# Eleven-phase attention, MLP, prototype and expert-mixture stack over eight blocks

A Trainium2 kernel in raw Bass, and a series of changes to it. Each change is traced through the code, then its result is given.

The kernel runs eleven phases (attention with heads, MLPs, a prototype lookup, and a routed set of experts) over eight blocks held in `X`. Each engine but the sync engine runs the same `phases` loop: at each `step` it works on one block, finishes the previous block (`tail`) and prepares the next one (`prep`). The tensor engine writes products and transposes into the eight banks of `PS`, the scalar and vector engines read them back into buffers that often have two halves, and the Pool engine does part of the normalisation. Order between engines comes from semaphores, most of them wrapped in `Event`, where `count(p, b, k)` gives the value reached after `k` increments of block `b` in phase `p`. The sync engine stores each block after `x_final` counts it.

## The inputs

The reference program's inputs, by name, type and shape:

~~~text
x: float32 [8, 128, 128]
cond_1024: float32 [8, 128]
ctx_1024: float32 [8, 77, 128]
mask_BxS2_bf0: bool [8, 77]
mask_BxS2_bf1: bool [8, 77]
mask_SxS_bk0: bool [128, 128]
L0_xcond_ada_w: float32 [128, 768]
L0_xcond_ada_b: float32 [768]
L0_xcond_qkv_w: float32 [128, 384]
L0_xcond_qkv_b: float32 [384]
L0_xcond_sa_proj_w: float32 [128, 128]
L0_xcond_sa_proj_b: float32 [128]
L0_xcond_q_w: float32 [128, 128]
L0_xcond_q_b: float32 [128]
L0_xcond_kv_w: float32 [128, 256]
L0_xcond_kv_b: float32 [256]
L0_xcond_ca_proj_w: float32 [128, 128]
L0_xcond_ca_proj_b: float32 [128]
L0_xcond_fc1_w: float32 [128, 512]
L0_xcond_fc1_b: float32 [512]
L0_xcond_fc2_w: float32 [512, 128]
L0_xcond_fc2_b: float32 [128]
L1_xcond_w_ada: float32 [128, 1152]
L1_xcond_b_ada: float32 [1152]
L1_xcond_w_qkv: float32 [128, 384]
L1_xcond_b_qkv: float32 [384]
L1_xcond_w_so: float32 [128, 128]
L1_xcond_b_so: float32 [128]
L1_xcond_w_q: float32 [128, 128]
L1_xcond_b_q: float32 [128]
L1_xcond_w_kv: float32 [128, 256]
L1_xcond_b_kv: float32 [256]
L1_xcond_w_co: float32 [128, 128]
L1_xcond_b_co: float32 [128]
L1_xcond_w_m1: float32 [128, 1024]
L1_xcond_b_m1: float32 [1024]
L1_xcond_w_m2: float32 [512, 128]
L1_xcond_b_m2: float32 [128]
L2_xcond_adaLN_W: float32 [128, 1152]
L2_xcond_adaLN_b: float32 [1152]
L2_xcond_norm1_w: float32 [128]
L2_xcond_qkv_W: float32 [128, 384]
L2_xcond_attn_out_W: float32 [128, 128]
L2_xcond_normc_w: float32 [128]
L2_xcond_cq_W: float32 [128, 128]
L2_xcond_ck_W: float32 [128, 128]
L2_xcond_cv_W: float32 [128, 128]
L2_xcond_co_W: float32 [128, 128]
L2_xcond_norm2_w: float32 [128]
L2_xcond_mlp_W1: float32 [128, 512]
L2_xcond_mlp_b1: float32 [512]
L2_xcond_mlp_W2: float32 [512, 128]
L2_xcond_mlp_b2: float32 [128]
L3_xcond_ln_gamma: float32 [128]
L3_xcond_ln_beta: float32 [128]
L3_xcond_Wq: float32 [128, 128]
L3_xcond_Wk: float32 [128, 128]
L3_xcond_Wv: float32 [128, 128]
L3_xcond_router_W: float32 [384, 3]
L3_xcond_router_b: float32 [3]
L3_xcond_e_w1: float32 [3, 384, 256]
L3_xcond_e_b1: float32 [3, 256]
L3_xcond_e_w2: float32 [3, 256, 128]
L3_xcond_e_b2: float32 [3, 128]
L3_xcond_gate_w1: float32 [384, 128]
L3_xcond_gate_b1: float32 [128]
L3_xcond_gate_w2: float32 [128, 128]
L3_xcond_gate_b2: float32 [128]
L3_xcond_out_w: float32 [128, 128]
L3_xcond_out_b: float32 [128]
~~~

## The kernel

This version passes the check below. Parts that the changes do not touch are left out, as marked.

~~~python
from contextlib import ExitStack
import numpy as np
import concourse.bass as bass
from concourse import mybir
P = 128
NB = 8
H, HD = 16, 8
NC = 77
CH = 4
NCH = H // CH
TOPK = 16
HID = 4
NE = 3
NEG = -float(2 ** 100)
REPLACED = -3.0e38
SCALE = float(HD) ** -0.5
SCALE3 = float(P) ** -0.5
SELF, CROSS, TOP, ROPE, GELU, GLU, GELUT, PROTO, EXPERTS = (
    "self", "cross", "top", "rope", "gelu", "glu", "gelut", "proto", "experts")
PHASES = [SELF, CROSS, GELU, SELF, TOP, GLU, ROPE, CROSS, GELUT, PROTO, EXPERTS]
LAYER = [0, 0, 0, 1, 1, 1, 2, 2, 2, 3, 3]
HEADS = (SELF, CROSS, TOP, ROPE)
MLPS = (GELU, GLU, GELUT)
CTX = (CROSS, TOP, PROTO)
EPS = [1e-6, 1e-6, 1e-5, 1e-5]
WEIGHTS = [
# ... lines 27 to 32 left out
WCOL, WSIZE = [], []
# ... lines 34 to 40 left out
VECTORS = [("ada", 0, 6), ("qkv", 0, 3), ("so", 0, 1), ("q", 0, 1), ("kv", 0, 2), ("co", 0, 1), ("m1", 0, 4),
# ... lines 42 to 50 left out
NVEC = _at
C_ID, C_HEAD, C_COS, C_SIN, C_WIN, NCONST = 0, 128, 144, 272, 400, 528
def kinds(**rates):
    out = {}
    for names, rate in rates.items():
        for k in {"heads": HEADS, "mlps": MLPS, "ctx": CTX}.get(names, (names,)):
            out[k] = out.get(k, 0) + rate
    return out
class Event:
    def __init__(self, sem, rates):
        self.sem, self.rates, self.base = sem, rates, [0]
        for kind in PHASES:
            self.base.append(self.base[-1] + NB * rates.get(kind, 0))
    def count(self, p, b, k):
        return self.base[p] + self.rates[PHASES[p]] * b + k
    def all_of(self, p):
        return self.base[p + 1]
def wait(eng, event, count):
    if isinstance(count, int) and count <= 0:
        return
    eng.wait_ge(event.sem, count)
def wait_apart(eng, event, count, fulfilled):
    wait(eng, event, count)
    eng.wait_ge(*fulfilled)
def build(nc, x, ctx_t, cond_t, vec, consts, rows, key_mask0, key_mask2, self_mask, w_dram, out):
    fp32, bf16, u8 = mybir.dt.float32, mybir.dt.bfloat16, mybir.dt.uint8
    ALU, ACT, AX = mybir.AluOpType, mybir.ActivationFunctionType, mybir.AxisListType
    ctx = ExitStack()
    with ctx:
        def sb(name, shape, dt=fp32):
            return ctx.enter_context(nc.sbuf_tensor(name, shape, dt))
        def sem(name):
            return ctx.enter_context(nc.semaphore(name))
        def event(name, **rates):
            return Event(sem(name), kinds(**rates))
        X = sb("X", [P, NB, P])
        CT = sb("CT", [P, NB, NC])
        condT = sb("condT", [P, NB])
        silu_cond = sb("silu_cond", [P, NB])
        VEC = sb("VEC", [P, NVEC])
        CONST = sb("CONST", [P, NCONST])
        W = [sb(f"W{l}", [P, WSIZE[l]]) for l in range(4)]
        rope_w = sb("rope_w", [P, 2, P])
        ident_b = sb("ident_b", [P, P], bf16)
        window_b = sb("window_b", [P, P], bf16)
# ... lines 96 to 100 left out
        PRM = sb("PRM", [P, 10, 4, NB])
# ... lines 102 to 110 left out
        XN = sb("XN", [P, 2, P])
        HT = sb("HT", [P, 2, P])
        CS = sb("CS", [P, 2, NC])
        QK = sb("QK", [P, 2, 2, P])
        rope_prod = sb("rope_prod", [P, 2, 2, P])
        V = sb("V", [P, 2, H, 32])
        KM = sb("KM", [P, 2, H, P])
        MX = sb("MX", [P, 2, CH])
        D = sb("D", [P, 2, CH, P])
        E = sb("E", [P, 2, CH, P])
        PT = sb("PT", [P, 2, CH, P])
# ... lines 122 to 127 left out
        OT = sb("OT", [P, NCH, P])
        rsum = sb("rsum", [P, H])
        ON = sb("ON", [P, P])
        ONT = sb("ONT", [P, P])
        Y = sb("Y", [P, P])
        G = sb("G", [P, 2, HID, P])
        SG = sb("SG", [P, 2, HID, P])
        NX = sb("NX", [P, NB, P])
        EV = sb("EV", [P, NB, P])
        V3 = sb("V3", [P, 2, P])
        sum3 = sb("sum3", [P, 2, 2])
        LG = sb("LG", [NE, P])
        LGT = sb("LGT", [P, NB, NE])
        PR = sb("PR", [P, NB, NE])
        rt = sb("rt", [P, 4, NB])
        HE = sb("HE", [P, 2, 7, P])
        YB = sb("YB", [P, 4, P])
        TH = sb("TH", [P, P])
        RT = sb("RT", [P, P])
        R3 = sb("R3", [P, P])
        PS = ctx.enter_context(nc.psum_tensor("PS", [P, 8, 512], fp32))
        BS, BT, BO, BA, BB, BC = 0, 2, 4, 5, 6, 7
        ident = CONST[:, C_ID:C_ID + P]
        def w(l, name, at=0, n=P):
            c = WCOL[l][name] + at
            return W[l][:, c:c + n]
        def vcol(l, name, j=0, rows=P):
            c = VCOL[l, name] + j
            return VEC[0:rows, c:c + 1]
        def bank(i, a, b, rows=P):
            return PS[0:rows, i, a:b]
# ... lines 159 to 169 left out
        v_proj = event("v_proj", heads=1, proto=1)
        v_ready = event("v_ready", heads=1, proto=1)
        qk_proj = event("qk_proj", heads=1, proto=1)
        qk_ready = event("qk_ready", self=1, cross=1, top=1, proto=1)
        rope_mults = event("rope_mults", rope=1)
        rope_ready = event("rope_ready", rope=1)
        km_ready = event("km_ready", heads=NCH)
        s_done = event("s_done", heads=NCH)
        max_done = event("max_done", self=NCH, cross=NCH, rope=NCH)
        sub_done = event("sub_done", self=NCH, cross=NCH, rope=NCH)
# ... lines 180 to 187 left out
        exp_done = event("exp_done", self=NCH, cross=NCH, rope=NCH)
        t_done = event("t_done", heads=NCH)
        pt_ready = event("pt_ready", heads=NCH)
        pv_done = event("pv_done", heads=NCH)
        oT_copied = event("oT_copied", heads=1)
        otr_done = event("otr_done", heads=1)
        rsum_ready = event("rsum_ready", heads=1)
        on_ready = event("on_ready", heads=1)
        onT_done = event("onT_done", heads=1)
        onT_ready = event("onT_ready", heads=1)
        y_done = event("y_done", heads=1, mlps=1)
        y_gated = event("y_gated", heads=1, mlps=1)
        yT_done = event("yT_done", heads=1, mlps=1)
        x_updated = event("x_updated", heads=1, mlps=1)
        fc1_done = event("fc1_done", mlps=1)
        act_done = event("act_done", mlps=1)
        glu_ready = event("glu_ready", glu=1)
        ps_done = event("ps_done", proto=1)
        pmax_done = event("pmax_done", proto=1)
        psub_done = event("psub_done", proto=1)
        pexp_done = event("pexp_done", proto=1)
        prec_done = event("prec_done", proto=1)
        pw_ready = event("pw_ready", proto=1)
        pwT_done = event("pwT_done", proto=1)
        pwT_ready = event("pwT_ready", proto=1)
        ev_done = event("ev_done", proto=1)
        ev_ready = event("ev_ready", proto=1)
        lg_done = event("lg_done", proto=1)
        lg_ready = event("lg_ready", proto=1)
        lgT_done = event("lgT_done", proto=1)
        lgT_ready = event("lgT_ready", proto=1)
        router_done = sem("router_done")
        router_exp = sem("router_exp")
        eh_done = event("eh_done", experts=1)
        eh_ready = event("eh_ready", experts=1)
        ey_done = event("ey_done", experts=1)
        eb_ready = event("eb_ready", experts=1)
        tanh_ready = event("tanh_ready", experts=1)
        mix_done = event("mix_done", experts=3)
        rT_done = event("rT_done", experts=1)
        rT_ready = event("rT_ready", experts=1)
        r_done = event("r_done", experts=1)
        delta_done = event("delta_done", experts=2)
        x_final = event("x_final", experts=1)
        stored = sem("stored")
        here = (loaded["small"], 48)
        def nk(kind):
            return NC if kind in CTX else P
        def hidden_banks(kind, par):
            if kind in (GLU, EXPERTS):
                return (BS, BS + 1) if par == 0 else (BT, BT + 1)
            return (BS + par,)
        def s_free(eng, p, b, c):
            kind = PHASES[p]
            ev = exp1_done if kind == TOP else sub_done
            if isinstance(b, int) and b == 0 and c < 2:
                banks_left(eng, p)
            else:
                wait(eng, ev, ev.count(p, b, c - 1))
        def banks_left(eng, p):
            if p == 0:
                return
            before = PHASES[p - 1]
            if before in (SELF, CROSS, ROPE):
                wait(eng, sub_done, sub_done.all_of(p - 1))
            if before == TOP:
                wait(eng, exp1_done, exp1_done.all_of(p - 1))
            if before in MLPS:
                ev = glu_ready if before == GLU else act_done
                wait(eng, ev, ev.all_of(p - 1))
            if before == PROTO:
                wait(eng, psub_done, psub_done.all_of(p - 1))
        block = ctx.enter_context(nc.Block())
        def run(step, setup):
# ... lines 262 to 268 left out
        def phases(fori, step, layer_setup, prep_only, tail_only):
            layer_setup(0)
            prep_only(0, 0, 0)
            last = len(PHASES) - 1
            for p in range(last + 1):
                step(p, 0, 0, (p - 1, NB - 1) if p else None, (p, 1))
                with fori(0, 3) as i:
                    for side in range(2):
                        b = 2 * i + (1 + side)
                        par = (1 + side) % 2
                        step(p, b, par, (p, b - 1), (p, b + 1))
                if p < last and LAYER[p + 1] != LAYER[p]:
                    layer_setup(LAYER[p + 1])
                step(p, NB - 1, 1, (p, NB - 2), (p + 1, 0) if p < last else None)
            tail_only(last, NB - 1, 1)
        @block.sync
        def _(sp):
            sp.dma_start(VEC[:, :], vec).then_inc(loaded["small"], 16)
            sp.dma_start(CONST[:, :], consts).then_inc(loaded["small"], 16)
            sp.dma_start(condT[:, :], cond_t).then_inc(loaded["small"], 16)
            sp.dma_start(CT[:, :, :], ctx_t).then_inc(loaded["x"], 16)
            sp.dma_start(W[1][:, :], w_dram[1]).then_inc(loaded["w1"], 16)
            sp.dma_start(W[3][:, :], w_dram[3]).then_inc(loaded["w3"], 16)
            p = len(PHASES) - 1
            with sp.Fori(0, NB) as b:
                sp.wait_ge(x_final.sem, x_final.count(p, b, 1))
                sp.dma_start(out[b, :, :], X[:, b, :]).then_inc(stored, 16)
            sp.wait_ge(stored, 16 * NB)
        @block.gpsimd
        def _(pool):
            pool.memset(minus_half[:, :], -0.5).then_inc(consts_ready, 1)
            def layer_setup(l):
                pass
            def norm(p, b, par):
                wait(pool, stats_done, stats_done.count(p, b, 2))
                pool.tensor_scalar(var_eps[:, par:par + 1], mean_var[:, par, 1:2], EPS[LAYER[p]], None,
                                   ALU.add).then_inc(rstd_done.sem, 1)
                wait(pool, rstd_done, rstd_done.count(p, b, 1))
                pool.tensor_tensor(rstd[:, par:par + 1], var_eps[:, par:par + 1], minus_half[:, :],
                                   ALU.pow).then_inc(rstd_done.sem, 1)
            def context(p, b, par):
                if not (isinstance(b, int) and b < 2):
                    wait(pool, qk_proj, qk_proj.count(p, b, -1))
                pool.tensor_copy(CS[:, par, :], CT[:, b, :]).then_inc(ctx_ready.sem, 1)
# ... lines 313 to 325 left out
            def rotate(p, b, par):
                wait(pool, rope_mults, rope_mults.count(p, b, 1))
                pool.tensor_tensor(QK[:, par, :, :], rope_prod[:, 0, :, :], rope_prod[:, 1, :, :],
                                   ALU.add).then_inc(rope_ready.sem, 1)
# ... lines 330 to 339 left out
            def prep_only(p, b, par):
                pool.wait_ge(loaded["small"], 48)
                norm(p, b, par)
                for c in range(NCH):
                    mask_heads(p, b, par, c)
            def step(p, b, par, tail, prep):
                top_main = PHASES[p] == TOP
                pk = PHASES[prep[0]] if prep else None
                if tail and PHASES[tail[0]] == TOP:
                    select(*tail, 3)
                if pk in CTX:
                    context(*prep, 1 - par)
                if pk and pk != EXPERTS:
                    norm(*prep, 1 - par)
                if top_main:
# ... lines 355 to 365 left out
                    mask_heads(*prep, 1 - par, 3)
            def tail_only(p, b, par):
                pass
            pool.dma_start(W[2][:, :], w_dram[2]).then_inc(loaded["w2"], 16)
            pool.dma_start(rows_bc[:, :], rows.partition_broadcast(P)).then_inc(loaded["rows"], 16)
            pool.wait_ge(loaded["x"], 32)
            phases(pool.Fori, step, layer_setup, prep_only, tail_only)
        @block.scalar
        def _(act):
            act.dma_start(X[:, :, :], x).then_inc(loaded["x"], 16)
            act.dma_start(W[0][:, :], w_dram[0]).then_inc(loaded["w0"], 16)
            act.dma_start(key_mask_u[:, 0, :], key_mask0).then_inc(loaded["masks"], 16)
            act.dma_start(key_mask_u[:, 1, :], key_mask2).then_inc(loaded["masks"], 16)
            act.dma_start(self_mask_u[:, :], self_mask).then_inc(loaded["masks"], 16)
            act.wait_ge(loaded["small"], 48)
            act.activation(silu_cond[:, :], condT[:, :], ACT.Silu).then_inc(silu_ready, 1)
            def layer_setup(l):
                act.wait_ge(params_ready, SETUP_DONE[l])
            def modulate(p, b, par):
                wait(act, xnT_done, xnT_done.count(p, b, 1))
                col = b if p < 9 else 0
                dst = HT[:, par, :] if PHASES[p] != PROTO else NX[:, b, :]
                act.activation(dst, bank(BA, 384, 512), ACT.Identity, scale=PRM[:, p, 0, col:col + 1] if isinstance(col, int) else PRM[:, p, 0, bass.ds(col, 1)],
                               bias=PRM[:, p, 1, col:col + 1] if isinstance(col, int) else PRM[:, p, 1, bass.ds(col, 1)]).then_inc(h_ready.sem, 1)
            def copy_qk(p, b, par):
                kind, l, n = PHASES[p], LAYER[p], nk(PHASES[p])
                if kind == ROPE:
                    return
                wait(act, qk_proj, qk_proj.count(p, b, 1))
                if kind == SELF:
                    act.activation(QK[:, par, 0, :], bank(BA, 128, 256), ACT.Identity, bias=vcol(l, "qkv", 0))
                    act.activation(QK[:, par, 1, :], bank(BA, 256, 384), ACT.Identity,
                                   bias=vcol(l, "qkv", 1)).then_inc(qk_ready.sem, 1)
                elif l in (0, 1):
                    act.activation(QK[:, par, 0, :], bank(BA, 128, 256), ACT.Identity, bias=vcol(l, "q"))
                    act.activation(QK[:, par, 1, 0:n], bank(BA, 256, 256 + n), ACT.Identity,
# ... lines 402 to 405 left out
            def exps(p, b, c):
                kind, n, r = PHASES[p], nk(PHASES[p]), c % 2
                if kind == TOP:
                    wait(act, negm_ready, negm_ready.count(p, b, c + 1))
                    wait(act, left_a_ready, left_a_ready.count(p, b, c + 1))
                    wait(act, sel_ready, sel_ready.count(p, b, c - 1))
                    for j in range(CH):
                        ins = act.activation(E1[:, r, j, :], bank(BS + r, j * n, j * n + n), ACT.Exp,
                                             scale=SCALE, bias=MX[:, r, j:j + 1])
                    ins.then_inc(exp1_done.sem, 1)
                    return
                wait(act, sub_done, sub_done.count(p, b, c + 1))
                wait(act, t_done, t_done.count(p, b, c - 1))
                act.activation(E[:, r, :, 0:n], D[:, r, :, 0:n], ACT.Exp,
                               scale=SCALE).then_inc(exp_done.sem, 1)
            def copy_pt(p, b, c):
                n, r = nk(PHASES[p]), c % 2
                wait(act, t_done, t_done.count(p, b, c + 1))
                wait(act, pv_done, pv_done.count(p, b, c - 1))
                act.activation(PT[0:n, r, :, :], bank(BT + r, 0, CH * P, n), ACT.Copy).then_inc(pt_ready.sem, 1)
            def copy_o(p, b):
                wait(act, pv_done, pv_done.count(p, b, NCH))
                act.activation(OT[:, :, :], bank(BO, 0, 512), ACT.Copy).then_inc(oT_copied.sem, 1)
            def copy_on(p, b):
                wait(act, onT_done, onT_done.count(p, b, 1))
                act.activation(ONT[:, :], bank(BC, 0, P), ACT.Copy).then_inc(onT_ready.sem, 1)
            def gate(p, b):
                wait(act, y_done, y_done.count(p, b, 1))
                act.activation(Y[:, :], bank(BC, 128, 256), ACT.Identity, scale=PRM[:, p, 2, bass.ds(b, 1)],
                               bias=PRM[:, p, 3, bass.ds(b, 1)]).then_inc(y_gated.sem, 1)
            def hidden(p, b, par):
                kind, l = PHASES[p], LAYER[p]
                if kind in MLPS:
                    wait(act, fc1_done, fc1_done.count(p, b, 1))
                    func = {GELU: ACT.Gelu, GELUT: ACT.Gelu_apprx_tanh, GLU: ACT.Silu}[kind]
                    dst = SG if kind == GLU else G
                    src = hidden_banks(kind, par)[0]
                    for j in range(HID):
                        ins = act.activation(dst[:, par, j, :], bank(src, j * P, j * P + P), func,
                                             bias=vcol(l, "m1", j))
                    ins.then_inc(act_done.sem, 1)
                if kind == EXPERTS:
                    wait(act, eh_done, eh_done.count(p, b, 1))
                    for j in range(7):
                        src = hidden_banks(kind, par)[j // 4]
                        ins = act.activation(HE[:, par, j, :], bank(src, j % 4 * P, j % 4 * P + P), ACT.Silu,
                                             bias=expert_bias[:, j, bass.ds(b, 1)])
                    ins.then_inc(eh_ready.sem, 1)
            def proto_exp(p, b, par):
                wait(act, psub_done, psub_done.count(p, b, 1))
                act.activation(E[:, par, 0, 0:NC], D[:, par, 0, 0:NC], ACT.Exp, scale=SCALE3,
                               accum_out=sum3[:, par, 0:1]).then_inc(pexp_done.sem, 1)
            def prep_only(p, b, par):
                modulate(p, b, par)
                copy_qk(p, b, par)
            def step(p, b, par, tail, prep):
# ... lines 462 to 467 left out
                if tk == PROTO:
                    wait(act, pwT_done, pwT_done.count(*tail, 1))
                    act.activation(PT[0:NC, 1 - par, 0, :], bank(BT + 1 - par, 0, P, NC),
                                   ACT.Copy).then_inc(pwT_ready.sem, 1)
                if pk and pk != EXPERTS:
                    modulate(*prep, 1 - par)
                if tk in HEADS:
                    copy_pt(*tail, 3)
                if kind in HEADS and kind != TOP:
                    exps(p, b, 0)
                if kind == TOP:
                    exps(p, b, 0)
                if kind in MLPS:
                    hidden(p, b, par)
                if kind == PROTO:
                    proto_exp(p, b, par)
                if tk == PROTO:
                    wait(act, ev_done, ev_done.count(*tail, 1))
                    act.activation(EV[:, tail[1], :], bank(BO, 0, P), ACT.Copy).then_inc(ev_ready.sem, 1)
                if kind in HEADS:
                    copy_pt(p, b, 0)
                if tk in HEADS:
                    copy_o(*tail)
                if pk in HEADS or pk == PROTO:
                    copy_qk(*prep, 1 - par)
                if kind in HEADS:
                    exps(p, b, 1)
                if tk == PROTO:
                    wait(act, lg_done, lg_done.count(*tail, 1))
                    act.activation(LG[:, :], bank(BB, 0, P, NE), ACT.Identity,
                                   bias=router_bias[:, bass.ds(tail[1], 1)]).then_inc(lg_ready.sem, 1)
                if kind in HEADS:
                    copy_pt(p, b, 1)
                    exps(p, b, 2)
                if tk in HEADS:
                    copy_on(*tail)
                if tk in HEADS or tk in MLPS:
                    gate(*tail)
                if kind == TOP:
                    exps(p, b, 3)
                if tk == PROTO:
                    wait(act, lgT_done, lgT_done.count(*tail, 1))
                    act.activation(LGT[:, tail[1], :], bank(BC, 0, NE), ACT.Copy).then_inc(lgT_ready.sem, 1)
                    if kind == EXPERTS:
                        act.wait_ge(router_done, 2)
                        act.activation(PR[:, :, :], PR[:, :, :], ACT.Exp).then_inc(router_exp, 1)
                if kind == EXPERTS:
                    hidden(p, b, par)
                if tk == EXPERTS:
                    expert_tail(*tail)
            def expert_tail(p, b):
                wait(act, eb_ready, eb_ready.count(p, b, 1))
                act.activation(TH[:, :], YB[:, 3, :], ACT.Tanh, scale=0.5).then_inc(tanh_ready.sem, 1)
                wait(act, rT_done, rT_done.count(p, b, 1))
                act.activation(RT[:, :], bank(BC, 0, P), ACT.Copy).then_inc(rT_ready.sem, 1)
            def tail_only(p, b, par):
                expert_tail(p, b)
            phases(act.Fori, step, layer_setup, prep_only, tail_only)
        @block.tensor
        def _(pe):
            def layer_setup(l):
# ... lines 529 to 534 left out
                else:
                    wait(pe, on_ready, on_ready.base[LAYER.index(l)])
                src = silu_cond if l < 2 else condT
                if l < 3:
# ... lines 539 to 584 left out
            def scores(p, b, par, c):
# ... lines 586 to 592 left out
                if kind == CROSS:
                    m = key_mask_b[0:1, 0 if l == 0 else 1, :].rearrange("p (b k) -> p b k", b=NB)
                    ins = pe.matmul(o, ones_b[:, :], m[:, b, :].unsqueeze(1).broadcast_to([1, CH, n]),
                                    start=False, stop=True)
                elif masked:
                    m = self_mask_b if kind == ROPE else window_b
                    ins = pe.matmul(o, ident_b[:, :], m[:, :].unsqueeze(1).broadcast_to([P, CH, P]),
                                    start=False, stop=True)
                ins.then_inc(s_done.sem, 1)
            def transposes(p, b, c):
                n, r = nk(PHASES[p]), c % 2
                if PHASES[p] == TOP:
                    wait(pe, sel_ready, sel_ready.count(p, b, c + 1))
                else:
                    wait(pe, exp_done, exp_done.count(p, b, c + 1))
                if isinstance(b, int) and b == 0 and c < 2 and p and PHASES[p - 1] == GLU:
                    wait(pe, glu_ready, glu_ready.all_of(p - 1))
                wait(pe, pt_ready, pt_ready.count(p, b, c - 1))
                for j in range(CH):
                    ins = pe.transpose(bank(BT + r, j * P, j * P + P, n), E[:, r, j, 0:n], ident)
                ins.then_inc(t_done.sem, 1)
            def values(p, b, par, c):
                n, r = nk(PHASES[p]), c % 2
                wait(pe, pt_ready, pt_ready.count(p, b, c + 1))
                if c == 0:
                    wait(pe, oT_copied, oT_copied.count(p, b, 0))
                    if isinstance(b, int) and b == 0 and p:
                        pass
                for j in range(CH):
                    ins = pe.matmul(PS[32 * j:32 * j + 32, BO, c * P:c * P + P], V[0:n, par, CH * c + j, :],
                                    PT[0:n, r, j, :], start=True, stop=True, skip_group_check=True)
                ins.then_inc(pv_done.sem, 1)
            def tail_transpose(p, b):
                wait(pe, oT_copied, oT_copied.count(p, b, 1))
                wait(pe, on_ready, on_ready.count(p, b, 0))
                for c in range(NCH):
                    ins = pe.transpose(bank(BB, c * P, c * P + P), OT[:, c, :], ident)
                ins.then_inc(otr_done.sem, 1)
            def tail_on(p, b):
                wait(pe, on_ready, on_ready.count(p, b, 1))
                wait(pe, x_updated, x_updated.count(p, b, 0))
                pe.transpose(bank(BC, 0, P), ON[:, :], ident).then_inc(onT_done.sem, 1)
            def tail_y(p, b):
                l = LAYER[p]
                wait(pe, onT_ready, onT_ready.count(p, b, 1))
                pe.matmul(bank(BC, 128, 256), w(l, "co" if PHASES[p] in CTX else "so"), ONT[:, :], start=True,
                          stop=True).then_inc(y_done.sem, 1)
            def fc1(p, b, par):
                kind, l = PHASES[p], LAYER[p]
                wait(pe, h_ready, h_ready.count(p, b, 1))
                if isinstance(b, int) and b == 0:
                    banks_left(pe, p)
                if kind == GLU and par == 1:
                    wait(pe, pt_ready, pt_ready.all_of(p - 1))
                for i, bk in enumerate(hidden_banks(kind, par)):
# ... lines 648 to 651 left out
            def fc2(p, b, par):
                kind, l = PHASES[p], LAYER[p]
                ev = glu_ready if kind == GLU else act_done
                wait(pe, ev, ev.count(p, b, 1))
                wait(pe, x_updated, x_updated.count(p, b, 0))
                for j in range(HID):
                    ins = pe.matmul(bank(BC, 128, 256), w(l, "m2", j * P), G[:, par, j, :], start=(j == 0),
                                    stop=(j == HID - 1))
                ins.then_inc(y_done.sem, 1)
            def tail_yT(p, b):
                wait(pe, y_gated, y_gated.count(p, b, 1))
                pe.transpose(bank(BC, 256, 384), Y[:, :], ident).then_inc(yT_done.sem, 1)
            def proto_scores(p, b, par):
                wait(pe, qk_ready, qk_ready.count(p, b, 1))
                if isinstance(b, int) and b == 0:
                    banks_left(pe, p)
                pe.matmul(bank(BS + par, 0, NC), QK[:, par, 0, :], QK[:, par, 1, 0:NC], start=True,
                          stop=True).then_inc(ps_done.sem, 1)
            def expert_hidden(p, b, par):
                if isinstance(b, int) and b == 0:
                    banks_left(pe, p)
                    wait(pe, ev_ready, ev_ready.all_of(p - 1))
                if par == 1:
                    wait(pe, pwT_ready, pwT_ready.all_of(p - 1))
                for j in range(7):
                    o = bank(hidden_banks(EXPERTS, par)[j // 4], j % 4 * P, j % 4 * P + P)
                    name, at = ("e1", j * 3 * P) if j < 6 else ("gate1", 0)
                    pe.matmul(o, w(3, name, at), NX[:, b, :], start=True, stop=False)
                    ins = pe.matmul(o, w(3, name, at + P), EV[:, b, :], start=False, stop=True)
                ins.then_inc(eh_done.sem, 1)
            def expert_out(p, b, par):
                wait(pe, eh_ready, eh_ready.count(p, b, 1))
                wait(pe, eb_ready, eb_ready.count(p, b, 0))
                for e in range(NE):
                    for r in range(2):
                        pe.matmul(bank(BO, e * P, e * P + P), HE[:, par, 2 * e + r, :],
                                  w(3, "e2", (2 * e + r) * P), start=(r == 0), stop=(r == 1))
                pe.matmul(bank(BO, 384, 512), HE[:, par, 6, :], w(3, "gate2"), start=True,
                          stop=True).then_inc(ey_done.sem, 1)
            def expert_mix(p, b):
                wait(pe, mix_done, mix_done.count(p, b, 3))
                wait(pe, delta_done, delta_done.count(p, b, 0))
                pe.transpose(bank(BC, 0, P), R3[:, :], ident).then_inc(rT_done.sem, 1)
                wait(pe, rT_ready, rT_ready.count(p, b, 1))
                pe.matmul(bank(BC, 128, 256), RT[:, :], w(3, "out"), start=True, stop=True).then_inc(r_done.sem, 1)
            def prep_only(p, b, par):
                pe.wait_ge(params_ready, SETUP_DONE[0])
                xn_transpose(p, b, par)
                project_v(p, b, par)
                project_qk(p, b, par)
            def step(p, b, par, tail, prep):
# ... lines 703 to 705 left out
                if kind in HEADS:
                    scores(p, b, par, 0)
                if kind in MLPS:
                    fc1(p, b, par)
                if kind == PROTO:
# ... lines 711 to 714 left out
                if tk == PROTO:
                    wait(pe, pw_ready, pw_ready.count(*tail, 1))
                    pe.transpose(bank(BT + 1 - par, 0, P, NC), E[:, 1 - par, 0, 0:NC],
                                 ident).then_inc(pwT_done.sem, 1)
                if pk and pk != EXPERTS:
                    xn_transpose(*prep, 1 - par)
                if kind in HEADS:
                    scores(p, b, par, 1)
                if tk in HEADS:
                    values(*tail, 1 - par, 3)
                if tk in MLPS:
                    fc2(*tail, 1 - par)
                if pk in HEADS or pk == PROTO:
                    project_v(*prep, 1 - par)
                if kind in HEADS:
                    transposes(p, b, 0)
                if tk == PROTO:
                    wait(pe, pwT_ready, pwT_ready.count(*tail, 1))
                    wait(pe, ev_ready, ev_ready.count(*tail, 0))
                    pe.matmul(bank(BO, 0, P), V3[0:NC, 1 - par, :], PT[0:NC, 1 - par, 0, :], start=True,
                              stop=True).then_inc(ev_done.sem, 1)
                if kind in HEADS:
                    scores(p, b, par, 2)
                if pk in HEADS or pk == PROTO:
                    project_qk(*prep, 1 - par)
                if kind in HEADS:
                    values(p, b, par, 0)
                if tk in HEADS:
                    tail_transpose(*tail)
                if kind in HEADS:
                    transposes(p, b, 1)
                if tk == PROTO:
                    wait(pe, ev_ready, ev_ready.count(*tail, 1))
                    wait(pe, lg_ready, lg_ready.count(*tail, 0))
                    pe.matmul(bank(BB, 0, P, NE), w(3, "router", 0, NE), NX[:, tail[1], :], start=True, stop=False)
                    pe.matmul(bank(BB, 0, P, NE), w(3, "router", 3, NE), EV[:, tail[1], :], start=False,
                              stop=True).then_inc(lg_done.sem, 1)
                if kind in HEADS:
                    scores(p, b, par, 3)
                    values(p, b, par, 1)
                if tk in HEADS:
                    tail_on(*tail)
                if kind in HEADS:
                    transposes(p, b, 2)
                if tk in HEADS:
                    tail_y(*tail)
                if tk in HEADS or tk in MLPS:
                    tail_yT(*tail)
                if tk == PROTO:
                    wait(pe, lg_ready, lg_ready.count(*tail, 1))
                    wait_apart(pe, lgT_ready, lgT_ready.count(*tail, 0), here)
                    pe.transpose(bank(BC, 0, NE), LG[:, :], ident[0:NE, 0:NE]).then_inc(lgT_done.sem, 1)
                if kind == EXPERTS:
                    expert_hidden(p, b, par)
                if tk == EXPERTS:
                    expert_out(*tail, 1 - par)
                    expert_mix(*tail)
            def tail_only(p, b, par):
                expert_out(p, b, par)
                expert_mix(p, b)
            phases(pe.Fori, step, layer_setup, prep_only, tail_only)
        @block.vector
        def _(dve):
            dve.memset(ones_b[:, :], 1.0).then_inc(consts_ready, 1)
            dve.memset(V[:, :, :, :], 0.0).then_inc(consts_ready, 1)
            dve.wait_ge(loaded["small"], 48)
            dve.tensor_copy(ident_b[:, :], CONST[:, C_ID:C_ID + P]).then_inc(consts_ready, 1)
            dve.tensor_copy(window_b[:, :], CONST[:, C_WIN:C_WIN + P]).then_inc(consts_ready, 1)
            dve.wait_ge(consts_ready, 5)
            dve.memset(V[:, :, :, HD:HD + 1], 1.0).then_inc(consts_ready, 1)
            dve.wait_ge(loaded["masks"], 48)
            dve.tensor_scalar(self_mask_b[:, :], self_mask_u[:, :], -NEG, NEG, ALU.mult,
                              ALU.add).then_inc(consts_ready, 1)
# ... lines 788 to 793 left out
            def chained(ins):
                setup_count[0] += 1
                ins.then_inc(params_ready, 1)
                dve.wait_ge(params_ready, setup_count[0])
            def layer_setup(l):
                def ps(j):
                    return bank(BB, j * NB, j * NB + NB)
                if l == 3:
                    dve.wait_ge(loaded["rows"], 16)
# ... lines 803 to 849 left out
            def statistics(p, b, par):
                wait(dve, stats_done, stats_done.count(p, b, 0))
                if p:
                    wait(dve, x_updated, x_updated.count(p - 1, b, 1))
                dve.bn_stats(stats[:, par, :], X[:, b, :]).then_inc(stats_done.sem, 1)
                wait_apart(dve, stats_done, stats_done.count(p, b, 1), here)
                dve.bn_aggr(mean_var[:, par, :], stats[:, par, :]).then_inc(stats_done.sem, 1)
            def normalise(p, b, par):
                wait(dve, rstd_done, rstd_done.count(p, b, 2))
                dve.tensor_scalar(XN[:, par, :], X[:, b, :], mean_var[:, par, 0:1], rstd[:, par:par + 1],
                                  ALU.subtract, ALU.mult).then_inc(xn_ready.sem, 1)
            def copy_v(p, b, par):
                n = nk(PHASES[p])
                wait(dve, v_proj, v_proj.count(p, b, 1))
                if PHASES[p] == PROTO:
                    wait(dve, ev_done, ev_done.count(p, b, -1))
                    dve.tensor_copy(V3[0:n, par, :], bank(BA, 0, P, n)).then_inc(v_ready.sem, 1)
                else:
                    dve.tensor_copy(V[0:n, par, :, 0:HD],
                                    bank(BA, 0, P, n).rearrange("p (h d) -> p h d", h=H)).then_inc(v_ready.sem, 1)
            def rope(p, b):
                wait(dve, qk_proj, qk_proj.count(p, b, 1))
                wait(dve, rope_ready, rope_ready.count(p, b, 0))
                for i, at in ((0, C_COS), (1, C_SIN)):
                    ins = dve.tensor_tensor(
# ... lines 875 to 877 left out
            def maxima(p, b, c):
                n, r = nk(PHASES[p]), c % 2
                wait(dve, s_done, s_done.count(p, b, c + 1))
                dve.tensor_reduce(MX[:, r, :], bank(BS + r, 0, CH * n).rearrange("p (h k) -> p h k", h=CH), AX.X,
                                  ALU.max).then_inc(max_done.sem, 1)
            def subtract(p, b, c):
                n, r = nk(PHASES[p]), c % 2
                wait(dve, max_done, max_done.count(p, b, c + 1))
                wait(dve, exp_done, exp_done.count(p, b, c - 1))
                dve.tensor_tensor(D[:, r, :, 0:n], bank(BS + r, 0, CH * n).rearrange("p (h k) -> p h k", h=CH),
                                  MX[:, r, :].unsqueeze(2).broadcast_to([P, CH, n]),
                                  ALU.subtract).then_inc(sub_done.sem, 1)
# ... lines 890 to 912 left out
            def norm_out(p, b):
# ... lines 914 to 917 left out
                dve.tensor_tensor(ON[:, :].rearrange("p (h d) -> p h d", d=HD), o[:, :, 0:HD],
                                  rsum[:, :].unsqueeze(2).broadcast_to([P, H, HD]),
                                  ALU.mult).then_inc(on_ready.sem, 1)
            def residual(p, b):
                wait(dve, yT_done, yT_done.count(p, b, 1))
                dve.tensor_tensor(X[:, b, :], X[:, b, :], bank(BC, 256, 384), ALU.add).then_inc(x_updated.sem, 1)
            def glu(p, b, par):
                wait(dve, act_done, act_done.count(p, b, 1))
                src = hidden_banks(GLU, par)[1]
                for j in range(HID):
                    ins = dve.scalar_tensor_tensor(G[:, par, j, :], bank(src, j * P, j * P + P),
                                                   vcol(1, "m1", HID + j), SG[:, par, j, :], ALU.add, ALU.mult)
                ins.then_inc(glu_ready.sem, 1)
            def proto_softmax(p, b, par):
# ... lines 932 to 934 left out
                dve.tensor_scalar(D[:, par, 0, 0:NC], bank(BS + par, 0, NC), MX[:, par, 0:1], None,
                                  ALU.subtract).then_inc(psub_done.sem, 1)
                wait(dve, pexp_done, pexp_done.count(p, b, 1))
                dve.reciprocal(sum3[:, par, 1:2], sum3[:, par, 0:1]).then_inc(prec_done.sem, 1)
# ... lines 939 to 941 left out
            def router_softmax():
                p = PHASES.index(PROTO)
                wait(dve, lgT_ready, lgT_ready.all_of(p))
                dve.tensor_reduce(rt[:, 0, :], LGT[:, :, :], AX.X, ALU.max).then_inc(router_done, 1)
                dve.wait_ge(router_done, 1)
# ... lines 947 to 956 left out
            def expert_tail(p, b):
                wait(dve, ey_done, ey_done.count(p, b, 1))
                dve.tensor_tensor(YB[:, :, :], bank(BO, 0, 512), rows_bc[:, 0:512],
                                  ALU.add).then_inc(eb_ready.sem, 1)
                wait(dve, eb_ready, eb_ready.count(p, b, 1))
                dve.tensor_scalar(R3[:, :], YB[:, 0, :], PR[:, b, 0:1], None, ALU.mult).then_inc(mix_done.sem, 1)
                for e in (1, 2):
                    wait(dve, mix_done, mix_done.count(p, b, e))
                    dve.scalar_tensor_tensor(R3[:, :], YB[:, e, :], PR[:, b, e:e + 1], R3[:, :], ALU.mult,
                                             ALU.add).then_inc(mix_done.sem, 1)
                wait(dve, r_done, r_done.count(p, b, 1))
                dve.tensor_tensor(R3[:, :], bank(BC, 128, 256), rows_bc[:, 512:640],
                                  ALU.add).then_inc(delta_done.sem, 1)
                wait(dve, tanh_ready, tanh_ready.count(p, b, 1))
                wait(dve, delta_done, delta_done.count(p, b, 1))
                dve.scalar_tensor_tensor(R3[:, :], TH[:, :], 1.0, R3[:, :], ALU.add,
                                         ALU.mult).then_inc(delta_done.sem, 1)
                wait(dve, delta_done, delta_done.count(p, b, 2))
                dve.scalar_tensor_tensor(X[:, b, :], R3[:, :], 0.5, X[:, b, :], ALU.mult,
                                         ALU.add).then_inc(x_final.sem, 1)
            def prep_only(p, b, par):
                statistics(p, b, par)
                normalise(p, b, par)
                copy_v(p, b, par)
# ... lines 981 to 1025 left out
            def tail_only(p, b, par):
                expert_tail(p, b)
            phases(dve.Fori, step, layer_setup, prep_only, tail_only)
SETUP_DONE = [14, 28, 47, 57]
CONSTS = 9
def pack(inputs):
    def a(name):
        return np.asarray(inputs[name])
    def rows(m):
        k = m.shape[0] // P
        return m.reshape(k, P, -1).transpose(1, 0, 2).reshape(P, -1)
# ... lines 1037 to 1076 left out
def constants():
# ... lines 1078 to 1083 left out
    c[:, C_COS:C_COS + P] = np.tile(np.cos(emb).astype(np.float32).T, (H, 2))
    c[:, C_SIN:C_SIN + P] = np.tile(np.sin(emb).astype(np.float32).T, (H, 2))
# ... lines 1086 to 1088 left out
def kernel(**inputs):
# ... lines 1090 to 1093 left out
    for name, arr in pack(inputs).items():
        arrays["in_" + name] = arr
        aps[name] = nc.dram_tensor("in_" + name, arr.shape, mybir.dt.from_np(arr.dtype), kind="ExternalInput").ap()
    out = nc.dram_tensor("out", (NB, P, P), mybir.dt.float32, kind="ExternalOutput").ap()
# ... lines 1098 to 1102 left out
~~~

## The check

Each version is built for the chip and then run in the instruction-level simulator with its race detector on. The run must end, and the outputs must be finite and agree with the reference within bounds. A version can fail by a data race (a PSUM bank conflict among them), a semaphore race, a deadlock, NaN or inf, wrong values, a read of memory that it has not written, or a refusal by the build. The simulator fills memory that was never written with NaN and refuses most reads of bytes that still belong to an earlier tile.

## Change 1, to the kernel above

This one passes the check and is taken as given; a later change starts from it.

~~~diff
--- before.py
+++ after.py
@@ -730,7 +730,6 @@
                     transposes(p, b, 0)
                 if tk == PROTO:
                     wait(pe, pwT_ready, pwT_ready.count(*tail, 1))
-                    wait(pe, ev_ready, ev_ready.count(*tail, 0))
                     pe.matmul(bank(BO, 0, P), V3[0:NC, 1 - par, :], PT[0:NC, 1 - par, 0, :], start=True,
                               stop=True).then_inc(ev_done.sem, 1)
                 if kind in HEADS:
~~~

## Change 2, to the kernel above

~~~diff
--- before.py
+++ after.py
@@ -477,7 +477,7 @@
                     exps(p, b, 0)
                 if kind == TOP:
                     exps(p, b, 0)
-                if kind in MLPS:
+                if kind in MLPS or kind == EXPERTS:
                     hidden(p, b, par)
                 if kind == PROTO:
                     proto_exp(p, b, par)
@@ -511,8 +511,6 @@
                     if kind == EXPERTS:
                         act.wait_ge(router_done, 2)
                         act.activation(PR[:, :, :], PR[:, :, :], ACT.Exp).then_inc(router_exp, 1)
-                if kind == EXPERTS:
-                    hidden(p, b, par)
                 if tk == EXPERTS:
                     expert_tail(*tail)
             def expert_tail(p, b):
@@ -665,14 +663,17 @@
                 wait(pe, qk_ready, qk_ready.count(p, b, 1))
                 if isinstance(b, int) and b == 0:
                     banks_left(pe, p)
+                elif not (isinstance(b, int) and b == 1):
+                    wait(pe, psub_done, psub_done.count(p, b, -1))
                 pe.matmul(bank(BS + par, 0, NC), QK[:, par, 0, :], QK[:, par, 1, 0:NC], start=True,
                           stop=True).then_inc(ps_done.sem, 1)
             def expert_hidden(p, b, par):
                 if isinstance(b, int) and b == 0:
                     banks_left(pe, p)
                     wait(pe, ev_ready, ev_ready.all_of(p - 1))
-                if par == 1:
                     wait(pe, pwT_ready, pwT_ready.all_of(p - 1))
+                elif not (isinstance(b, int) and b == 1):
+                    wait(pe, eh_ready, eh_ready.count(p, b, -1))
                 for j in range(7):
                     o = bank(hidden_banks(EXPERTS, par)[j // 4], j % 4 * P, j % 4 * P + P)
                     name, at = ("e1", j * 3 * P) if j < 6 else ("gate1", 0)
@@ -862,7 +863,6 @@
                 n = nk(PHASES[p])
                 wait(dve, v_proj, v_proj.count(p, b, 1))
                 if PHASES[p] == PROTO:
-                    wait(dve, ev_done, ev_done.count(p, b, -1))
                     dve.tensor_copy(V3[0:n, par, :], bank(BA, 0, P, n)).then_inc(v_ready.sem, 1)
                 else:
                     dve.tensor_copy(V[0:n, par, :, 0:HD],
~~~

The change moves the scalar engine's EXPERTS call of `hidden` earlier in `step`, edits waits in `proto_scores` and `expert_hidden`, and removes the `ev_done` wait from `copy_v`. Two things are to be checked: whether at the first EXPERTS step `eh_done` can arrive without scalar work placed after `hidden`, and whether the matmul reading a `V3` half is finished before `copy_v` rewrites that half.

At the first EXPERTS step the scalar queue now holds `hidden` before the copy into `EV[:, tail[1], :]` for PROTO block 7. `hidden` waits for `eh_done` of 1. On the tensor queue `expert_hidden` comes after `wait(pe, ev_ready, ev_ready.count(*tail, 1))`, which needs 8, and the eighth `ev_ready` comes from that later copy. The two engines would wait on each other there. That step follows all the PROTO steps, and the second place is reached within PROTO.

In PROTO's step for block 1, tail is block 0 and prep is block 2, both on half 0 of `V3`. The tensor engine issues `project_v` for block 2 first, and then the matmul that reads `V3[0:NC, 1 - par, :]` for block 0. `copy_v` for block 2 now waits only for `v_proj.count(p, b, 1)`, which covers tensor work up to `project_v`. The removed count was 2 - 1 = 1, the `ev_done` of block 0's matmul. `copy_v` therefore rewrites half 0 with no order against that matmul's read.

Verdict: it fails with a data race.

Result: the version failed with a data race.

~~~text
RaceCondition: Single-core race (core 0)
WRITE(V3) without proper synchronization with prior op READ(V3) which is PE instruction #2722, but this WRITE is only synchronized with PE instructions through #2721.
Prior Instruction I-5951 :  PE Matmult wait:S[ev_ready]>=R[PE_tmp_5928] out=[dt.float32@PS_set+2048:[[4096, 128], [1, 128]]] in=[dt.float32@PT_set:[[1024, 77], [1, 128]], dt.float32@V3_set:[[256, 77], [1, 128]]] start_tensor_calc=True stop_tensor_calc=True tile_size=(128, 128) tile_position=(0, 0)  update:S[ev_done]++1
Current Instruction I-8565 : DVE TensorCopy wait:S[v_proj]>=R[DVE_tmp_8562] out=[dt.float32@V3_set:[[256, 77], [1, 128]]] in=[dt.float32@PS_set+2560:[[4096, 77], [1, 128]]]  update:S[v_ready]++1
~~~

## Change 3, on top of change 1

~~~diff
--- before.py
+++ after.py
@@ -57,8 +57,8 @@
             out[k] = out.get(k, 0) + rate
     return out
 class Event:
-    def __init__(self, sem, rates):
-        self.sem, self.rates, self.base = sem, rates, [0]
+    def __init__(self, sem, rates, first=0):
+        self.sem, self.rates, self.base = sem, rates, [first]
         for kind in PHASES:
             self.base.append(self.base[-1] + NB * rates.get(kind, 0))
     def count(self, p, b, k):
@@ -83,6 +83,8 @@
             return ctx.enter_context(nc.semaphore(name))
         def event(name, **rates):
             return Event(sem(name), kinds(**rates))
+        def open_event(name, **rates):
+            return Event(sem(name), kinds(**rates), 1)
         X = sb("X", [P, NB, P])
         CT = sb("CT", [P, NB, NC])
         condT = sb("condT", [P, NB])
@@ -198,7 +200,7 @@
         y_done = event("y_done", heads=1, mlps=1)
         y_gated = event("y_gated", heads=1, mlps=1)
         yT_done = event("yT_done", heads=1, mlps=1)
-        x_updated = event("x_updated", heads=1, mlps=1)
+        x_updated = open_event("x_updated", heads=1, mlps=1)
         fc1_done = event("fc1_done", mlps=1)
         act_done = event("act_done", mlps=1)
         glu_ready = event("glu_ready", glu=1)
@@ -215,7 +217,7 @@
         lg_done = event("lg_done", proto=1)
         lg_ready = event("lg_ready", proto=1)
         lgT_done = event("lgT_done", proto=1)
-        lgT_ready = event("lgT_ready", proto=1)
+        lgT_ready = open_event("lgT_ready", proto=1)
         router_done = sem("router_done")
         router_exp = sem("router_exp")
         eh_done = event("eh_done", experts=1)
@@ -227,7 +229,7 @@
         rT_done = event("rT_done", experts=1)
         rT_ready = event("rT_ready", experts=1)
         r_done = event("r_done", experts=1)
-        delta_done = event("delta_done", experts=2)
+        delta_done = open_event("delta_done", experts=2)
         x_final = event("x_final", experts=1)
         stored = sem("stored")
         here = (loaded["small"], 48)
@@ -372,6 +374,7 @@
             phases(pool.Fori, step, layer_setup, prep_only, tail_only)
         @block.scalar
         def _(act):
+            act.sem_inc(lgT_ready.sem, 1)
             act.dma_start(X[:, :, :], x).then_inc(loaded["x"], 16)
             act.dma_start(W[0][:, :], w_dram[0]).then_inc(loaded["w0"], 16)
             act.dma_start(key_mask_u[:, 0, :], key_mask0).then_inc(loaded["masks"], 16)
@@ -624,7 +627,6 @@
                 ins.then_inc(pv_done.sem, 1)
             def tail_transpose(p, b):
                 wait(pe, oT_copied, oT_copied.count(p, b, 1))
-                wait(pe, on_ready, on_ready.count(p, b, 0))
                 for c in range(NCH):
                     ins = pe.transpose(bank(BB, c * P, c * P + P), OT[:, c, :], ident)
                 ins.then_inc(otr_done.sem, 1)
@@ -681,7 +683,6 @@
                 ins.then_inc(eh_done.sem, 1)
             def expert_out(p, b, par):
                 wait(pe, eh_ready, eh_ready.count(p, b, 1))
-                wait(pe, eb_ready, eb_ready.count(p, b, 0))
                 for e in range(NE):
                     for r in range(2):
                         pe.matmul(bank(BO, e * P, e * P + P), HE[:, par, 2 * e + r, :],
@@ -744,7 +745,6 @@
                     transposes(p, b, 1)
                 if tk == PROTO:
                     wait(pe, ev_ready, ev_ready.count(*tail, 1))
-                    wait(pe, lg_ready, lg_ready.count(*tail, 0))
                     pe.matmul(bank(BB, 0, P, NE), w(3, "router", 0, NE), NX[:, tail[1], :], start=True, stop=False)
                     pe.matmul(bank(BB, 0, P, NE), w(3, "router", 3, NE), EV[:, tail[1], :], start=False,
                               stop=True).then_inc(lg_done.sem, 1)
@@ -774,6 +774,8 @@
             phases(pe.Fori, step, layer_setup, prep_only, tail_only)
         @block.vector
         def _(dve):
+            dve.sem_inc(x_updated.sem, 1)
+            dve.sem_inc(delta_done.sem, 1)
             dve.memset(ones_b[:, :], 1.0).then_inc(consts_ready, 1)
             dve.memset(V[:, :, :, :], 0.0).then_inc(consts_ready, 1)
             dve.wait_ge(loaded["small"], 48)
~~~

The change starts `x_updated`, `lgT_ready` and `delta_done` at base one with one opening increment each, and removes waits on `on_ready`, `eb_ready` and `lg_ready` from the tensor engine. Two things are to be checked: whether every wait on the three semaphores matches the opening increment, and whether remaining waits order the reads of `BB` and `BO` before `tail_transpose`, `expert_out` and the router matmuls overwrite them.

Each of the three events starts `base` at 1, and its producer adds one: the vector engine on `x_updated` and `delta_done`, the scalar engine on `lgT_ready`. The printed waits use `count` or `all_of`, so both sides move by one. `lgT_ready.all_of(p)` is 1 + 8 = 9, reached by the opening and eight copies. `delta_done.count(p, b, 1)` is 2b + 2, reached only after block b's first increment. A count that was 0 is now 1, met by the opening itself.

For `BB`, the removed `on_ready.count(p, b, 0)` is base + b. `tail_on` of the previous block already waited for that value, earlier on the tensor queue. The removed `lg_ready` value is likewise what the previous tail awaited before transposing `LG`.

For `BO`, `expert_mix` of block b-1 precedes `expert_out` of block b and waits for `mix_done` of 3b. The vector engine starts those mixes only after `wait(dve, eb_ready, eb_ready.count(p, b, 1))`, so its read of `BO` is finished. Block 0 follows `ev_ready.all_of(p - 1)` in `expert_hidden`.

Verdict: it passes the check.

Result: the version passed the check.

## Change 4, on top of change 3

~~~diff
--- before.py
+++ after.py
@@ -217,7 +217,7 @@
         lg_done = event("lg_done", proto=1)
         lg_ready = event("lg_ready", proto=1)
         lgT_done = event("lgT_done", proto=1)
-        lgT_ready = open_event("lgT_ready", proto=1)
+        lgT_ready = event("lgT_ready", proto=1)
         router_done = sem("router_done")
         router_exp = sem("router_exp")
         eh_done = event("eh_done", experts=1)
~~~

The change declares `lgT_ready` with `event` in place of `open_event`, so that its counts start at zero, and keeps the scalar engine's opening `sem_inc` on it. Two things are to be checked: whether the wait in `router_softmax` holds until the last block's copy into `LGT` is finished, and whether the previous `LGT` copy from bank `BC` ends before the tensor engine transposes `LG` into it.

The scalar engine adds 1 to `lgT_ready` at its start, then 1 after each of eight copies into `LGT[:, tail[1], :]`. `router_softmax` waits for `lgT_ready.all_of(p)`. With `base` starting at 0 this is 8, while the full total is 9. The opening and the copies of blocks 0 to 6 make 1 + 7 = 8. Block 7 is the tail of the first EXPERTS step, and its copy still needs the `EV` copy, the router matmuls, the `LG` copy and the transpose into `BC`. The wait passes with `LGT[:, 7, :]` unwritten, and the `tensor_reduce` over `LGT[:, :, :]` reads all eight blocks.

At `BC`, `wait_apart` asks for `lgT_ready.count(*tail, 0)`, which is b and, from block 1 on, is met by the opening and b - 1 copies. The line before it waits for `lg_ready.count(*tail, 1)`, raised by a scalar instruction queued after the `LGT` copy of block b-1. The Trainium skill's PSUM page gives ScalarE a strict FIFO queue, so that copy has ended. This place holds; the router maximum takes in memory not yet written.

Verdict: it reads memory that it has not written, or goes out of bounds.

Result: the version read memory that it had not written, or went out of bounds.

~~~text
RuntimeError: Attempt to read data for sbuf tensor LGT (id: 63) accessed memory that's partially uninitialized
~~~
